# A change to a kernel

A Trainium2 kernel in raw Bass. Each change is traced through the code before it is run; then its result is given, and at the end why.

## The inputs

The reference program's inputs, by name, type and shape:

~~~text
L0_attn_u: float32 [4, 2048, 512]
L0_attn_a: float32 [512]
L0_attn_b: float32 [512]
L0_attn_c: float32 [512]
L0_attn_d: float32 [512]
L0_attn_gate_w: float32 [512, 512]
L0_attn_gate_b: float32 [512]
L0_attn_d_lr_u: float32 [512, 4]
L0_attn_d_lr_v: float32 [4, 512]
L0_ffn_gate_up_packed: int32 [2816, 64]
L0_ffn_gate_up_scales: float16 [4, 2816]
L0_ffn_down_packed: int32 [512, 176]
L0_ffn_down_scales: float16 [11, 512]
L0_c: float32 [4, 512]
L0_wmod: float32 [512, 3072]
~~~

## The kernel

This version passes the check below. Parts that the changes do not touch are left out, as marked.

~~~python
import numpy as np
import concourse.bass as bass
from concourse import mybir
from contextlib import ExitStack
F32 = mybir.dt.float32
F32R = mybir.dt.float32r
F16 = mybir.dt.float16
I32 = mybir.dt.int32
ALU = mybir.AluOpType
ACT = mybir.ActivationFunctionType
P = 128
def adaln_block_kernel(nc, u, a, b, c, d, gate_w, gate_b, d_lr_u, d_lr_v,
                       gu_packed, gu_scales, dn_packed, dn_scales, cond, wmod, out):
    NB, T, D = u.shape
    HID = gu_packed.shape[0] // 2
    RANK = d_lr_u.shape[1]
    NMOD = wmod.shape[1] // D
    TOK = 512
    NSUB = TOK // P
    TPB = T // TOK
    DC = D // P
    NCH = HID // P
    WPG = P // 8
    SHIFT_UP = 2.0 ** 14
    LN_EPS = 1e-5
    RMS_EPS = 1e-6
    SA, CA, GA, SB, CB, GB = range(6)
    xv = u.rearrange("b (j s p) d -> (b j) s p d", p=P, s=NSUB)
    ov = out.rearrange("b (j s p) d -> (b j) s p d", p=P, s=NSUB)
    ug_dram = nc.dram_tensor("ug_scratch", [NB * TPB, P, DC, TOK], F32).ap()
    xn_dram = nc.dram_tensor("xnew_scratch", [NB * TPB, NSUB, P, D], F32).ap()
    gb_dram = nc.dram_tensor("gb_scratch", [NB, D], F32).ap()
    with ExitStack() as ctx:
        def sb(name, shape, dt, scope=ctx):
            return scope.enter_context(nc.sbuf_tensor(name, shape, dt))
        def pb(name):
            return ctx.enter_context(nc.psum_tensor(name, [P, 512], F32))
        def sem(name):
            return ctx.enter_context(nc.semaphore(name))
        W1 = sb("gu_w1", [P, DC, 2 * HID], F32R)
        W2 = sb("gu_w2", [P, DC, 2 * HID], F32R)
        with ExitStack() as early:
            WG = sb("gate_wT", [P, DC, D], F32, early)
        WG2 = sb("gate_w2", [P, DC, D], F32R)
        with ExitStack() as shared:
            chan = sb("chan", [P, DC, TOK], F32, shared)
            rows = sb("rows", [P, DC, TOK], F32, shared)
        hT2 = sb("hT_2", [P, DC, TOK], F32R)
        hT1 = sb("hT_1", [P, DC, TOK], F32R)
        xb = sb("xb", [P, 2, D], F32)
        two = sb("two", [P, 2, D], F32)
        ugo = sb("ugo", [P, 2, TOK], F32)
        ident = sb("ident", [P, P], F32)
        vec = sb("vec", [P, 5, DC], F32)
# ... lines 55 to 68 left out
        rsP = sb("rsP", [P, 2, 2], F32)
        ssq = sb("ssq", [P, NSUB], F32)
        rms = sb("rms", [P, NSUB, 2], F32)
        consts = sb("consts", [P, 3], F32)
        k_pow = consts[:, 0:1]
# ... lines 74 to 77 left out
        bc_ = vecs[:, 2, :]
        dlr = vecs[:, 3, :]
        deff = vecs[:, 4, :]
        cT = sb("cT", [P, DC, NB], F32)
        crow, csig = xb[0:NB, 0, :], xb[0:NB, 1, :]
        with ExitStack() as early:
            wm = sb("wm", [P, 2, DC, D], F32, early)
            mrow = sb("mrow", [NB, NMOD * D], F32, early)
            mtmp = sb("mtmp", [NB, D], F32, early)
            at_end = (NCH * 2 * D - 2 * DC * D - NMOD * D - D - DC * TOK)
            sb("unused", [P, at_end], F32, early)
            chan_b = sb("chan_b", [P, DC, TOK], F32, early)
            gwr = chan_b
        V1 = sb("dn_w1", [P, NCH, D], F32R)
        V2 = sb("dn_w2", [P, NCH, D], F32R)
        with ExitStack() as early:
            gpk = sb("gu_words", [P, 2 * NCH, D // 8], I32, early)
            dpk = sb("dn_words", [P, DC, HID // 8], I32, early)
            scl = sb("scales", [P, 2, 2 * HID], F16, early)
            raw = sb("raw", [P, 2, 512], F32, early)
            nib = sb("nib", [P, 2 * HID], I32, early)
            ident16 = sb("ident16", [P, P], F16, early)
        X1 = sb("ffn_x1", [P, DC, TOK], F32R)
        X2 = sb("ffn_x2", [P, DC, TOK], F32R)
        S = sb("silu_up", [P, 2, TOK], F32)
        H1 = sb("h1", [P, 2, TOK], F32R)
        H2 = sb("h2", [P, TOK], F32R)
        WG1 = sb("gate_hi", [P, DC, D], F32R)
        gbB = sb("gb_rows", [P, D], F32)
        fin = [xb[:, 0, :], xb[:, 1, :], two[:, 0, :], two[:, 1, :]]
        bank = [pb("bank0"), pb("bank1")]
        gps = pb("gate_ps")
        ups = pb("up_ps")
        yps = [pb(f"y_ps{s}") for s in range(NSUB)]
        dq_banks = [ups] + yps[0:2]
        xT_banks = yps[2:4]
        NDQ = len(dq_banks)
        modps = gps
        S_ = {n: sem(n) for n in """
            cond_in vec_in lr_in gw_in gpk_in dpk_in ident_ok const_ok
            csig_ok silu_ok cT_mm cT_ok mod_mm mod_row modt_mm modt_ok mod_fix gb_saved
            gw_mm gw_ok gw_dve vec_tanh vec_fix
            dq_mm dq_top dq_nib dq_raw dq_w1 dq_w2
            a_stat a_mv a_eps a_rstd a_norm xT_mm hT_ok modA_ok gate_mm gate_sig ug_done
            h1a_ok h2a_ok hsum_ok g_hi g_lo um_done lr_mm lr_prod lr_sum d_eff d_tmp coef_ok
            p_first p_scan carry_ok p_mul yT_ok yT_mm x_new p_stat p_mv p_eps p_rstd p_norm hT2_mm modP_ok x_next
            x1_ok x2_ok g_mm u_mm sig_ok gs_ok h_ok h1_ok h2_ok d_mm
            y_mm sq_ok rms_a rms_ok y_used out_ok gb_in
        """.split()}
        wm_in = [sem(f"wm_in{i}") for i in range(2)]
        scl_in = [sem(f"scl_in{i}") for i in range(2)]
        xa_in = [sem(f"xa_in{i}") for i in range(NSUB)]
        xb_in = [sem(f"xb_in{i}") for i in range(2)]
        fin_in = [sem(f"fin_in{i}") for i in range(NSUB)]
        ug_out = [sem(f"ug_out{i}") for i in range(2)]
        ug_in = sem("ug_in")
        xn_out = [sem(f"xn_out{i}") for i in range(2)]
        y_out = [sem(f"y_out{i}") for i in range(NSUB)]
        START = 1
        STARTED = {"dve": [S_[k] for k in ("gs_ok", "h_ok", "y_used")],
                   "pool": [S_[k] for k in ("out_ok", "h2_ok")],
                   "pe": [S_[k] for k in ("y_mm", "d_mm")], "sp": y_out, "act": [S_["sq_ok"]]}
        def early_tile(m):
            return isinstance(m, int) and m < TPB
        def hT_of(m):
            return chan_b if early_tile(m) and m % 2 else chan
        def wide(j, with_a):
            return not with_a or j == TPB - 1
        def yo(s, j, with_a):
            return rows[:, s - 2, :] if s >= 2 and wide(j, with_a) else ugo[:, s % 2, :]
        def late(j, with_a):
            return () if j == TPB - 1 else (2, 3) if with_a else (3,)
        GROUPS = [("gu", g, 1) for g in range(DC)] + [("dn", c_, min(4, NCH - c_)) for c_ in range(0, NCH, 4)]
        FIXES = 4
        UNITS = []
        for gi, (kind, c0, nc_) in enumerate(GROUPS):
            if kind == "gu":
                UNITS += [(gi, o, min(4, 2 * NCH - o), kind, c0, P * o) for o in range(0, 2 * NCH, 4)]
            else:
                UNITS += [(gi, c_, DC, kind, c0 + c_, 0) for c_ in range(nc_)]
        NU = len(UNITS)
        FIRST_UNDER_END = NU - NCH + (NCH * D - DC * TOK) // D
        GROUP_END = [sum(1 for x in UNITS if x[0] <= gi) for gi in range(len(GROUPS))]
        def dq_blocks(uu):
            gi, b0, nb_, kind, ch, col = UNITS[uu]
            n_ = GROUPS[gi][2]
            v = nib[:, :].bitcast(F16)
            for i in range(nb_):
                blk = b0 + i if kind == "gu" else i * n_ + b0
                yield v[:, 2 * P * blk + 1:2 * P * (blk + 1):2]
        def dq_dst(uu, which):
            gi, b0, nb_, kind, ch, col = UNITS[uu]
            w = (W1, W2) if kind == "gu" else (V1, V2)
            return w[which][:, ch, col:col + P * nb_]
        MODS = [CA, SA, GA, GB, CB, SB]
        PROLOGUE = []
        todo, unpacked = list(range(NU)), set()
        def some(n_, may_unpack=True):
            steps = []
            while todo and len(steps) < n_:
                first = todo[0] == 0 or UNITS[todo[0]][0] != UNITS[todo[0] - 1][0]
                if first and UNITS[todo[0]][0] not in unpacked:
                    if not may_unpack:
                        break
                    unpacked.add(UNITS[todo[0]][0])
                    steps.append(("unpack", UNITS[todo[0]][0]))
                elif todo[0] >= FIRST_UNDER_END and ("gate", TPB - 1, DC - 1) not in PROLOGUE:
                    break
                else:
                    steps.append(("dq", todo.pop(0)))
            return steps
        MOD_STEPS = {0: [("mod", 2)], 1: [("fix", 2), ("modT", 2)], 2: [("mod", 3)], 3: [("fix", 3), ("mod", 4)],
                     4: [("modT", 4), ("mod", 5)], 5: [("modT", 5)]}
        PROLOGUE += [("xT", 0, s) for s in range(NSUB)] + some(2)
        for m in range(TPB):
            for e in range(DC):
                if m + 1 < TPB and m:
                    PROLOGUE += [("xT", m + 1, e)]
                PROLOGUE += some(1)
                if m == 0 and e == 0:
                    PROLOGUE += [("norm", 1, 0)]
                if m == 0 and e == 2:
                    PROLOGUE += [("norm", 1, 1)]
                if e == 0 and 1 < m + 1 < TPB:
                    PROLOGUE += [("norm", m + 1, 1)]
                if e == DC - 1 and m + 2 < TPB:
                    PROLOGUE += [("norm", m + 2, 0)]
                PROLOGUE += [("gate", m, e)] + MOD_STEPS.get(DC * m + e, [])
                if m == 0:
                    PROLOGUE += [("xT", 1, e)]
                PROLOGUE += some(1 + (m > 0 and e % 2), may_unpack=False)
        PROLOGUE += [("sum", 0)] + some(2) + [("deff", 0)]
        for e in range(DC):
            PROLOGUE += [("scan", e)] + some(1, may_unpack=False)
        PROLOGUE += [("yT", 0), ("yT", 1)] + some(1) + [("yT", 2)] + some(1) + [("hT2", 0), ("yT", 3)]
        PROLOGUE += some(2) + [("hT2", 1)] + some(1) + [("hT2", 2)] + some(1) + [("hT2", 3)] + some(2 * NU)
        MOD_T = [0, 1] + [x[1] for x in PROLOGUE if x[0] == "modT"]
        A_ORDER = [("xT", 0), ("xT", 1), ("xT", 2), ("xT", 3), ("gate", 0), ("gate", 1), ("gate", 2), ("gate", 3)]
        P_ORDER = [("yT", 0), ("yT", 1), ("yT", 2), ("hT2", 0), ("yT", 3), ("hT2", 1), ("hT2", 2), ("hT2", 3)]
        def freed(eng, piece, m, r, bt):
            kind, s = piece
            if kind == "xT":
                eng.wait_ge(S_["hT_ok"], 4 * m + s + 1)
            elif kind == "gate":
                eng.wait_ge(S_["gate_sig"], 4 * m + s + 1)
            elif kind == "lr":
                eng.wait_ge(S_["lr_prod"], bt + 1)
            elif kind == "yT":
                eng.wait_ge(S_["x_new"], 4 * r + s + 1)
            else:
                eng.wait_ge(S_["x_next"], 4 * r + s + 1)
        class Banks:
            def __init__(self, banks=bank):
                self.hist, self.banks = [], banks
            def take(self, eng, piece, m=None, r=None, bt=None):
                if len(self.hist) >= 2:
                    freed(eng, *self.hist[-2])
                if piece[0] == "lr":
                    self.hist[-2] = (piece, m, r, bt)
                    return self.banks[0]
                self.hist.append((piece, m, r, bt))
                return self.banks[(len(self.hist) - 1) % 2]
        def bank_of(piece, j, with_a):
            order = {"xT": A_ORDER, "gate": A_ORDER, "lr": [piece]}.get(piece[0], P_ORDER)
            return bank[order.index(piece) % 2]
        block = ctx.enter_context(nc.Block())
        @block.sync
        def _(sp):
            for first in STARTED["sp"]:
                sp.sem_inc(first, START)
            wmv = wmod.rearrange("(k p) (i d) -> i p k d", p=P, d=D)
            def load_mod(t):
                if t >= 2:
                    sp.wait_ge(S_["mod_mm"], t - 1)
                sp.dma_start(wm[:, t % 2, :, :], wmv[MODS[t]]).then_inc(wm_in[t % 2], 16)
            def load_scales(gi):
                kind, c0, n_ = GROUPS[gi]
                if gi >= 2:
                    sp.wait_ge(S_["dq_raw"], GROUP_END[gi - 2])
                if kind == "gu":
                    src, size = gu_scales[c0:c0 + 1, :], 2 * HID
                else:
                    src, size = dn_scales[c0:c0 + n_, :].rearrange("g o -> (g o)").unsqueeze(0), n_ * D
                sp.dma_start(scl[:, gi % 2, 0:size], src.broadcast_to([P, size])).then_inc(scl_in[gi % 2], 16)
            def load_x_attn(m, s):
                if early_tile(m):
                    if m:
                        sp.wait_ge(S_["xT_mm"], 4 * m + s - 3)
                elif s == 0:
                    sp.wait_ge(S_["gate_mm"], 4 * m)
                sp.dma_start(rows[:, s, :], xv[m, s, :, :]).then_inc(xa_in[s], 16)
            sp.dma_start(crow, cond).then_inc(S_["cond_in"], 16)
            load_x_attn(0, 0)
            load_x_attn(0, 1)
            load_mod(0)
            load_x_attn(0, 2)
            load_x_attn(0, 3)
            gsrc = gu_packed.rearrange("(c w j) k -> j w c k", w=WPG, j=8)
            for j in range(8):
                sp.dma_start(gpk[WPG * j:WPG * (j + 1), :, :], gsrc[j]).then_inc(S_["gpk_in"], 16)
            load_scales(0)
            load_mod(1)
            sp.dma_start(gwr[:, :, :], gate_w.rearrange("(c p) d -> p c d", p=P)).then_inc(S_["gw_in"], 16)
            with nc.allow_non_contiguous_dma(reason="small vectors by channel"):
                for i, v in enumerate((a, b, c, d, gate_b)):
                    sp.dma_start(vec[:, i, :], v.rearrange("(c p) -> p c", p=P)).then_inc(S_["vec_in"], 16)
                for c_ in range(DC):
                    sp.dma_start(lrv[:, c_, :], d_lr_v[:, P * c_:P * (c_ + 1)].rearrange("r p -> p r")
                                 ).then_inc(S_["lr_in"], 16)
            load_scales(1)
            load_mod(2)
            sp.dma_start(lru[:, :, :], d_lr_u.rearrange("(c p) r -> p c r", p=P)).then_inc(S_["lr_in"], 16)
            sp.dma_start(dpk[:, :, :], dn_packed.rearrange("(c p) k -> p c k", p=P)).then_inc(S_["dpk_in"], 16)
            def store_ug(m, e):
                sp.wait_ge(S_["ug_done"], 4 * m + e + 1)
                sp.dma_start(ug_dram[m, :, e, :], ugo[:, e % 2, :]).then_inc(ug_out[e % 2], 16)
            def load_ug(r, m):
                if m is not None:
                    sp.wait_ge(S_["ug_done"], 4 * m + 4)
                else:
                    sp.wait_ge(S_["x2_ok"], 4 * r)
                for k in range(2):
                    sp.wait_ge(ug_out[k], 32 * r + 32)
                sp.dma_start(chan[:, :, :], ug_dram[r, :, :, :]).then_inc(ug_in, 16)
            def load_x_prep(r, s, first):
                if s < 2:
                    if not first:
                        sp.wait_ge(S_["p_norm"], 4 * r)
                        sp.wait_ge(y_out[s], START + 16 * r - 16)
                        sp.wait_ge(xn_out[s % 2], 32 * r)
                else:
                    sp.wait_ge(xn_out[s % 2], 32 * r + 16)
                    sp.wait_ge(S_["p_norm"], 4 * r + s - 1)
                sp.dma_start(xb[:, s % 2, :], xv[r, s, :, :]).then_inc(xb_in[s % 2], 16)
            def store_x_new(r, s):
                sp.wait_ge(S_["x_new"], 4 * r + s + 1)
                sp.dma_start(xn_dram[r, s, :, :], xb[:, s % 2, :]).then_inc(xn_out[s % 2], 16)
            def load_x_final(n, s, r):
                if r is not None and s < 2:
                    sp.wait_ge(S_["p_norm"], 4 * r + s + 3)
                    sp.wait_ge(xn_out[s % 2], 32 * r + 32)
                elif r is not None:
                    sp.wait_ge(S_["hT2_mm"], 4 * r + s + 1)
                else:
                    sp.wait_ge(y_out[s], START + 16 * n)
                    sp.wait_ge(xn_out[s % 2], 32 * n + 32)
                sp.dma_start(fin[s], xn_dram[n, s, :, :]).then_inc(fin_in[s], 16)
            def store_out(n, s):
                sp.wait_ge(S_["out_ok"], START + 4 * n + s + 1)
                sp.dma_start(ov[n, s, :, :], fin[s]).then_inc(y_out[s], 16)
            def prep(r, m, first=False):
                load_ug(r, m)
                load_x_prep(r, 0, first)
                load_x_prep(r, 1, first)
                for s in range(NSUB):
                    store_x_new(r, s)
                    if s < 2:
                        load_x_prep(r, s + 2, first)
            for item in PROLOGUE:
                kind, q = item[0], item[1]
                if kind == "xT" and q < TPB - 1:
                    load_x_attn(q + 1, item[2])
                if kind == "mod" and q < NMOD - 1:
                    load_mod(q + 1)
                if kind == "modT" and q == 4:
                    sp.wait_ge(S_["mod_fix"], 2 * FIXES)
                    sp.dma_start(gb_dram, mrow[:, GB * D:(GB + 1) * D]).then_inc(S_["gb_saved"], 16)
                if kind == "gate":
                    store_ug(q, item[2])
                    if q == TPB - 1 and item[2] == 0:
                        load_ug(0, TPB - 2)
                if kind == "dq" and UNITS[q][1] == 0 and UNITS[q][0] + 1 < len(GROUPS) and UNITS[q][0] >= 1:
                    load_scales(UNITS[q][0] + 1)
                if kind == "sum":
                    load_x_prep(0, 0, True)
                    load_x_prep(0, 1, True)
            for s in range(NSUB):
                store_x_new(0, s)
                if s < 2:
                    load_x_prep(0, s + 2, True)
            def step(n, j, with_a, with_p):
                m, r = n + TPB, n + 1
                if j == 0:
                    if not isinstance(n, int) or n > 0:
                        sp.wait_ge(S_["out_ok"], START + 4 * n)
                    sp.wait_ge(S_["dq_w2"], NU)
                    sp.wait_ge(S_["gb_saved"], 16)
                    bt = n // TPB if isinstance(n, int) else (n_batch[0])
                    sp.dma_start(gbB[:, :], gb_dram[bt:bt + 1, :].broadcast_to([P, D]) if isinstance(bt, int)
                                 else gb_dram[bass.ds(bt, 1), :].broadcast_to([P, D])).then_inc(S_["gb_in"], 16)
                if with_a:
                    if j == 0:
                        for s in range(NSUB):
                            load_x_attn(m, s)
                    for e in range(DC):
                        store_ug(m, e)
                    if j < TPB - 1:
                        for s in range(NSUB):
                            load_x_attn(m + 1, s)
                if with_p:
                    prep(r, m if with_a else None, first=False)
                for s in range(NSUB):
                    load_x_final(n, s, r if with_p else None)
                for s in range(NSUB):
                    store_out(n, s)
            n_batch = [None]
            with sp.Fori(0, NB - 1) as bt:
                n_batch[0] = bt
                for j in range(TPB):
                    step(TPB * bt + j, j, True, True)
            for j in range(TPB):
                step(TPB * (NB - 1) + j, j, False, j < TPB - 1)
            for s in range(NSUB):
                sp.wait_ge(y_out[s], START + 16 * NB * TPB)
            sp.wait_ge(S_["gb_saved"], 16)
            for k in range(2):
                sp.wait_ge(xn_out[k], 32 * NB * TPB)
                sp.wait_ge(ug_out[k], 32 * NB * TPB)
        @block.gpsimd
        def _(pool):
            for first in STARTED["pool"]:
                pool.sem_inc(first, START)
            nc.gpsimd.memset(ident[:, :], 0.0).then_inc(S_["const_ok"], 1)
            nc.gpsimd.memset(k_pow[:, :], -0.5).then_inc(S_["const_ok"], 1)
            nc.gpsimd.memset(k_eps[:, 0:1], LN_EPS).then_inc(S_["const_ok"], 1)
            nc.gpsimd.memset(k_eps[:, 1:2], RMS_EPS * SHIFT_UP ** -2).then_inc(S_["const_ok"], 1)
            pool.wait_ge(S_["const_ok"], 4)
            nc.gpsimd.affine_select(out=ident[:, :], in_=ident[:, :], compare_op=ALU.not_equal, fill=1.0,
                                    base=0, pattern=[[-1, P]], channel_multiplier=1).then_inc(S_["ident_ok"], 1)
            pool.wait_ge(S_["ident_ok"], 1)
            nc.gpsimd.tensor_copy(ident16[:, :], ident[:, :]).then_inc(S_["ident_ok"], 1)
            def rstd(mv, rs, s, got, mid, done, idx):
                pool.wait_ge(S_[got], idx + 1)
                nc.gpsimd.tensor_tensor(rs[:, s % 2, 0:1], mv[:, s % 2, 1:2], k_eps[:, 0:1],
                                        ALU.add).then_inc(S_[mid], 1)
                pool.wait_ge(S_[mid], idx + 1)
                nc.gpsimd.tensor_tensor(rs[:, s % 2, 1:2], rs[:, s % 2, 0:1], k_pow[:, :],
                                        ALU.pow).then_inc(S_[done], 1)
            def rstd_a(m, s):
                rstd(mvA, rsA, s, "a_mv", "a_eps", "a_rstd", 4 * m + s)
            def rstd_p(r, s):
                rstd(mvP, rsP, s, "p_mv", "p_eps", "p_rstd", 4 * r + s)
            def final(n):
                for s in range(NSUB):
                    pool.wait_ge(S_["sq_ok"], START + 4 * n + s + 1)
                    nc.gpsimd.tensor_tensor(rms[:, s, 0:1], ssq[:, s:s + 1], k_eps[:, 1:2],
                                            ALU.add).then_inc(S_["rms_a"], 1)
                    pool.wait_ge(S_["rms_a"], 4 * n + s + 1)
                    nc.gpsimd.tensor_tensor(rms[:, s, 1:2], rms[:, s, 0:1], k_pow[:, :],
                                            ALU.pow).then_inc(S_["rms_ok"], 1)
            def dq_low(uu):
                pool.wait_ge(S_["dq_w1"], uu + 1)
                nc.gpsimd.tensor_tensor(dq_dst(uu, 1), raw[:, uu % 2, 0:P * UNITS[uu][2]], dq_dst(uu, 0).bitcast(F32),
                                        ALU.subtract).then_inc(S_["dq_w2"], 1)
            def chunk_h2(n, i):
                q = NCH * n + i
                pool.wait_ge(S_["h1_ok"], q + 1)
                if i:
                    pool.wait_ge(S_["d_mm"], START + (NCH - 1) * n + i)
                else:
                    pool.wait_ge(S_["y_mm"], START + 4 * n)
                nc.gpsimd.tensor_tensor(H2[:, :], S[:, i % 2, :], H1[:, i % 2, :].bitcast(F32),
                                        ALU.subtract).then_inc(S_["h2_ok"], 1)
            for s in range(NSUB):
                rstd_a(0, s)
            for item in PROLOGUE:
# ... lines 444 to 451 left out
                if item == ("hT2", 1):
                    rstd_p(0, NSUB - 1)
            for k in range(DC):
                pool.wait_ge(S_["g_hi"], k + 1)
                nc.gpsimd.tensor_tensor(WG2[:, k, :], WG[:, k, :], WG1[:, k, :].bitcast(F32),
                                        ALU.subtract).then_inc(S_["g_lo"], 1)
            def step(n, j, with_a, with_p):
                for i in range(NCH):
                    if with_a and i in (0, 1):
                        rstd_a(n + TPB, 2 * i)
                        rstd_a(n + TPB, 2 * i + 1)
                    for s in (late(j - 1, with_a) if i == 0 and j else ())[:-1]:
                        add_out(n - 1, s, j - 1, with_a)
                    chunk_h2(n, i)
                    if i == 0 and j:
                        add_out(n - 1, NSUB - 1, j - 1, with_a)
                    if with_a and i in (3, 4):
                        for e in (2 * i - 6, 2 * i - 5):
                            h_sum(n + TPB, e)
                    if with_p:
                        for s in {7: (0, 1), 8: (2,), 9: (3,)}.get(i, ()):
                            rstd_p(n + 1, s)
                final(n)
                for s in range(NSUB - len(late(j, with_a))):
                    add_out(n, s, j, with_a)
            def h_sum(m, e):
                pool.wait_ge(S_["h2a_ok"], 4 * (m - TPB) + e + 1)
                if e < 2:
                    pool.wait_ge(ug_out[e], 32 * m)
                    pool.wait_ge(S_["out_ok"], START + 4 * (m - TPB))
                else:
                    pool.wait_ge(ug_out[e % 2], 32 * m + 16)
                nc.gpsimd.tensor_tensor(ugo[:, e % 2, :], hT1[:, e, :].bitcast(F32),
                                        hT2[:, e, :].bitcast(F32), ALU.add
                                        ).then_inc(S_["hsum_ok"], 1)
            def add_out(n, s, j, with_a):
                pool.wait_ge(fin_in[s], 16 * n + 16)
                pool.wait_ge(S_["y_used"], START + 4 * n + s + 1)
                nc.gpsimd.tensor_tensor(fin[s], yo(s, j, with_a), fin[s], ALU.add).then_inc(S_["out_ok"], 1)
            with pool.Fori(0, NB - 1) as bt:
                for j in range(TPB):
# ... lines 493 to 496 left out
        def _(act):
            for first in STARTED["act"]:
                act.sem_inc(first, START)
            def batch_cols(dst, rows, bt, done):
                for i, row in enumerate(rows):
                    src = modT[:, bass.ds(bt, 1), row, :] if not isinstance(bt, int) else modT[:, bt:bt + 1, row, :]
                    ins = nc.scalar.activation(dst[:, i:i + 1, :], src, ACT.Copy)
                ins.then_inc(S_[done], 1)
                act.wait_ge(S_[done], bt + 1)
# ... lines 506 to 518 left out
            def gate_sig(m, e):
                act.wait_ge(S_["gate_mm"], 4 * m + e + 1)
                if e < 2:
                    if isinstance(m, int):
# ... lines 523 to 531 left out
            def h_evac(r, s, j_r, ffn_before):
                if j_r == 0 and s == 0:
                    batch_cols(modP, (SB, CB), bt_of(r), "modP_ok")
                act.wait_ge(S_["hT2_mm"], 4 * r + s + 1)
                src = bank_of(("hT2", s), 0, True)
                for c_ in range(DC):
                    ins = nc.scalar.activation(chan[:, c_, P * s:P * (s + 1)], src[:, P * c_:P * (c_ + 1)],
                                               ACT.Identity, bias=modP[:, 0, c_:c_ + 1], scale=modP[:, 1, c_:c_ + 1])
                ins.then_inc(S_["x_next"], 1)
            def split_x(r, c_, ffn_before):
                if c_ == 0:
                    act.wait_ge(S_["x_next"], 4 * r + 4)
                    if ffn_before:
                        act.wait_ge(S_["u_mm"], NCH * r)
                nc.scalar.activation(X1[:, c_, :], chan[:, c_, :], ACT.Copy).then_inc(S_["x1_ok"], 1)
            def chunk_sig(n, i):
                q = NCH * n + i
                act.wait_ge(S_["g_mm"], q + 1)
                act.wait_ge(S_["h2_ok"], START + (q - 1 if i else q))
                if i == 1:
                    act.wait_ge(S_["sq_ok"], START + 4 * n)
                nc.scalar.activation(S[:, i % 2, :], gps[:, :], ACT.Sigmoid, scale=SHIFT_UP).then_inc(S_["sig_ok"], 1)
            def chunk_h1(n, i):
                q = NCH * n + i
                act.wait_ge(S_["h_ok"], START + q + 1)
                if i == 0:
                    act.wait_ge(S_["y_mm"], START + 4 * n)
                else:
                    act.wait_ge(S_["d_mm"], START + (NCH - 1) * n + i - 1)
                nc.scalar.activation(H1[:, i % 2, :], S[:, i % 2, :], ACT.Copy).then_inc(S_["h1_ok"], 1)
            def final(n):
                act.wait_ge(S_["h2_ok"], START + NCH * n + NCH - 1)
                for s in range(NSUB):
                    act.wait_ge(S_["y_mm"], START + 4 * n + s + 1)
                    if s:
                        act.wait_ge(S_["sq_ok"], START + 4 * n + s)
                    nc.scalar.activation(S[:, 1, :], yps[s][:, :], ACT.Square, scale=float(D) ** -0.5,
                                         accum_out=ssq[:, s:s + 1]).then_inc(S_["sq_ok"], 1)
            cur = {}
            def bt_of(t):
                return t // TPB if isinstance(t, int) else cur["bt"] + 1
            act.wait_ge(S_["cond_in"], 16)
            nc.scalar.activation(csig, crow, ACT.Sigmoid).then_inc(S_["csig_ok"], 1)
            act.wait_ge(S_["cT_mm"], 1)
            nc.scalar.activation(cT[:, :, :], bank[0][:, 0:DC * NB].rearrange("p (c b) -> p c b", b=NB),
                                 ACT.Copy).then_inc(S_["cT_ok"], 1)
            def mod(t):
                i = MODS[t]
                act.wait_ge(S_["mod_mm"], t + 1)
                dst, src = mrow[:, D * i:D * (i + 1)], modps[0:NB, :]
                if i in (SB, CB):
                    dst = dst.rearrange("b (c j w) -> b c w j", j=8, w=WPG)
                    src = src.rearrange("b (c w j) -> b c w j", j=8, w=WPG)
                nc.scalar.activation(dst, src, ACT.Identity,
                                     bias=1.0 if i in (CA, CB) else 0.0).then_inc(S_["mod_row"], 1)
            def mod_T(t):
                act.wait_ge(S_["modt_mm"], MOD_T.index(t) + 1)
                nc.scalar.activation(modT[:, :, MODS[t], :],
                                     modps[:, 0:DC * NB].rearrange("p (c b) -> p b c", b=NB),
                                     ACT.Copy).then_inc(S_["modt_ok"], 1)
            def dq(uu):
                if uu == GROUP_END[DC - 1] and uu < FIRST_UNDER_END:
                    act.wait_ge(S_["gb_saved"], 16)
                if uu == FIRST_UNDER_END:
                    act.wait_ge(S_["ug_done"], 4 * TPB)
                    act.wait_ge(S_["xT_mm"], 4 * TPB)
                act.wait_ge(S_["dq_raw"], uu + 1)
                nc.scalar.activation(dq_dst(uu, 0), raw[:, uu % 2, 0:P * UNITS[uu][2]],
                                     ACT.Copy).then_inc(S_["dq_w1"], 1)
            mod(0)
            mod_T(0)
            mod(1)
            mod_T(1)
            for k in range(DC):
                act.wait_ge(S_["gw_mm"], k + 1)
                nc.scalar.activation(WG[:, k, :], bank[k % 2][:, :], ACT.Copy).then_inc(S_["gw_ok"], 1)
            act.wait_ge(S_["vec_in"], 80)
            nc.scalar.activation(aa[:, :], vec[:, 0, :], ACT.Tanh).then_inc(S_["vec_tanh"], 1)
            act.wait_ge(S_["modt_ok"], 2)
            for item in PROLOGUE:
                kind, q = item[0], item[1]
                if kind == "xT":
                    x_evac(q, item[2], q, None)
                elif kind == "gate":
                    gate_sig(q, item[2])
                elif kind == "dq":
                    dq(q)
                elif kind == "mod":
                    mod(q)
                elif kind == "modT":
                    mod_T(q)
                elif kind == "hT2":
                    if q == 0:
                        act.wait_ge(S_["modt_ok"], len(MOD_T))
                    h_evac(0, q, 0, False)
            act.wait_ge(S_["dq_w2"], NU)
            for c_ in range(DC):
                split_x(0, c_, False)
            act.wait_ge(S_["gate_mm"], 4 * TPB)
            for k in range(DC):
                nc.scalar.activation(WG1[:, k, :], WG[:, k, :], ACT.Copy).then_inc(S_["g_hi"], 1)
            def split_h(m):
                act.wait_ge(S_["hT_ok"], 4 * m + 4)
                for k in range(DC):
                    nc.scalar.activation(hT1[:, k, :], chan[:, k, :], ACT.Copy).then_inc(S_["h1a_ok"], 1)
            def step(n, j, with_a, with_p):
                m, r = n + TPB, n + 1
                for i in range(NCH):
                    chunk_sig(n, i)
                    chunk_h1(n, i)
                    if with_a:
                        if i in (1, 2):
                            for s in (2 * i - 2, 2 * i - 1):
                                x_evac(m, s, j, 4 * n + 4)
                        if i == 2:
                            split_h(m)
                        if i in (3, 4):
                            for e in (2 * i - 6, 2 * i - 5):
                                gate_sig(m, e)
                    if with_p:
                        for s in {8: (0,), 9: (1,), 10: (2, 3)}.get(i, ()):
                            h_evac(r, s, (j + 1) % TPB, True)
                if with_p:
                    for c_ in range(DC):
                        split_x(r, c_, True)
                final(n)
            with act.Fori(0, NB - 1) as bt:
                cur["bt"] = bt
                for j in range(TPB):
                    step(TPB * bt + j, j, True, True)
            for j in range(TPB):
                step(TPB * (NB - 1) + j, j, False, j < TPB - 1)
        @block.vector
        def _(dve):
            for first in STARTED["dve"]:
                dve.sem_inc(first, START)
            def norm_rows(m, h):
                s0 = 2 * h
                k = 4 * m + s0
                dve.wait_ge(S_["a_norm"], k)
                dve.wait_ge(S_["a_mv"], k)
                dve.wait_ge(xa_in[s0], 16 * m + 16)
                nc.vector.bn_stats(stat[:, 0, :], rows[:, s0, :]).then_inc(S_["a_stat"], 1)
                dve.wait_ge(xa_in[s0 + 1], 16 * m + 16)
                dve.wait_ge(S_["a_stat"], k + 1)
                nc.vector.bn_stats(stat[:, 1, :], rows[:, s0 + 1, :]).then_inc(S_["a_stat"], 1)
                nc.vector.bn_aggr(mvA[:, 0, :], stat[:, 0, :]).then_inc(S_["a_mv"], 1)
                dve.wait_ge(S_["a_stat"], k + 2)
                norm_a(m, s0)
                nc.vector.bn_aggr(mvA[:, 1, :], stat[:, 1, :]).then_inc(S_["a_mv"], 1)
                norm_a(m, s0 + 1)
            def norm_a(m, s):
                k = 4 * m + s
                dve.wait_ge(S_["a_rstd"], k + 1)
                nc.vector.tensor_scalar(rows[:, s, :], rows[:, s, :], mvA[:, s % 2, 0:1], rsA[:, s % 2, 1:2],
                                        ALU.subtract, ALU.mult).then_inc(S_["a_norm"], 1)
            def gated(m, e, j):
                k = 4 * m + e
                dve.wait_ge(S_["gate_sig"], k + 1)
                if early_tile(m):
                    if k >= 2:
                        dve.wait_ge(ug_out[e % 2], 32 * m + 16 * (e // 2))
                    h_ = hT_of(m)[:, e, :]
                else:
                    dve.wait_ge(S_["hsum_ok"], k - 4 * TPB + 1)
                    h_ = ugo[:, e % 2, :]
                nc.vector.scalar_tensor_tensor(out=ugo[:, e % 2, :], in0=h_, scalar=1.0,
                                               in1=two[:, e % 2, :], op0=ALU.mult, op1=ALU.mult,
                                               accum_out=usum[:, e, j:j + 1]).then_inc(S_["ug_done"], 1)
            def u_total(bt, m):
                dve.wait_ge(S_["ug_done"], 4 * m + 4)
                nc.vector.reduce_sum(umean[:, :], usum[:, :, :], mybir.AxisListType.X).then_inc(S_["um_done"], 1)
            def new_coef(bt):
                dve.wait_ge(S_["lr_in"], 16 * (1 + DC))
                dve.wait_ge(S_["lr_mm"], bt + 1)
                by_rank = bank_of(("lr", 0), 0, True)[:, 0:RANK].unsqueeze(1).broadcast_to([P, DC, RANK])
                nc.vector.tensor_tensor(lrp[:, :, :], by_rank, lrv[:, :, :], ALU.mult).then_inc(S_["lr_prod"], 1)
                dve.wait_ge(S_["lr_prod"], bt + 1)
                nc.vector.reduce_sum(dlr[:, :], lrp[:, :, :], mybir.AxisListType.X).then_inc(S_["lr_sum"], 1)
# ... lines 711 to 754 left out
            def scan_floor(r, e):
                if isinstance(r, int):
                    return 4 * min(r + TPB, NB * TPB) if r else 4 * TPB
                return 4 * (r + TPB)
            def add_x(r, s, after=None):
                k = 4 * r + s
# ... lines 761 to 773 left out
            def aggr_p(r, s):
                nc.vector.bn_aggr(mvP[:, s % 2, :], stat[:, 2 + s % 2, :]).then_inc(S_["p_mv"], 1)
# ... lines 776 to 790 left out
            def split_x(r, c_):
                dve.wait_ge(S_["x1_ok"], 4 * r + c_ + 1)
                nc.vector.tensor_tensor(X2[:, c_, :], chan[:, c_, :], X1[:, c_, :].bitcast(F32),
                                        ALU.subtract).then_inc(S_["x2_ok"], 1)
            def chunk_h(n, i, between=None):
                q = NCH * n + i
                s_ = S[:, i % 2, :]
                dve.wait_ge(S_["sig_ok"], q + 1)
                nc.vector.scalar_tensor_tensor(out=s_, in0=gps[:, :], scalar=SHIFT_UP, in1=s_,
                                               op0=ALU.mult, op1=ALU.mult).then_inc(S_["gs_ok"], 1)
                if between is not None:
                    between()
                dve.wait_ge(S_["u_mm"], q + 1)
                dve.wait_ge(S_["gs_ok"], START + q + 1)
                nc.vector.scalar_tensor_tensor(out=s_, in0=ups[:, :], scalar=SHIFT_UP, in1=s_,
                                               op0=ALU.mult, op1=ALU.mult).then_inc(S_["h_ok"], 1)
            def split_h(m):
                for k in range(DC):
                    dve.wait_ge(S_["h1a_ok"], 4 * (m - TPB) + k + 1)
                    nc.vector.tensor_tensor(hT2[:, k, :], chan[:, k, :], hT1[:, k, :].bitcast(F32),
                                            ALU.subtract).then_inc(S_["h2a_ok"], 1)
            def final(n, bt, j, with_a, subs):
                for s in subs:
                    if s == 0:
                        dve.wait_ge(S_["gb_in"], 16 * bt + 16)
                        dve.wait_ge(S_["out_ok"], START + 4 * n)
                    if s < 2:
                        done = min(n + 1 + TPB, NB * TPB) if isinstance(n, int) else n + 1 + TPB
                        dve.wait_ge(ug_out[s], 32 * done)
                    elif not wide(j, with_a):
                        dve.wait_ge(S_["out_ok"], START + 4 * n + s - 1)
                    elif with_a:
                        dve.wait_ge(S_["gate_mm"], 4 * (n + 1 + TPB))
                    dve.wait_ge(S_["rms_ok"], 4 * n + s + 1)
                    nc.vector.scalar_tensor_tensor(out=yo(s, j, with_a), in0=yps[s][:, :], scalar=rms[:, s, 1:2],
# ... lines 826 to 828 left out
            def bt_of(t):
                return t // TPB if isinstance(t, int) else cur["bt_" + str(cur["which"])]
            dve.wait_ge(S_["csig_ok"], 1)
            nc.vector.tensor_tensor(csig, csig, crow, ALU.mult).then_inc(S_["silu_ok"], 1)
# ... lines 833 to 842 left out
            def mod_fix(k, row):
                g_ = mrow[:, D * row:D * (row + 1)]
                dve.wait_ge(S_["mod_row"], MODS.index(row) + 1)
                nc.vector.tensor_scalar(mtmp[:, :], g_, 0.0, 2.0, ALU.is_ge, ALU.mult).then_inc(S_["mod_fix"], 1)
                dve.wait_ge(S_["mod_fix"], FIXES * k + 1)
                nc.vector.tensor_scalar(mtmp[:, :], mtmp[:, :], 1.0, None, ALU.subtract).then_inc(S_["mod_fix"], 1)
                nc.vector.scalar_tensor_tensor(out=g_, in0=g_, scalar=-1.0, in1=g_,
                                               op0=ALU.mult, op1=ALU.max).then_inc(S_["mod_fix"], 1)
                dve.wait_ge(S_["mod_fix"], FIXES * k + 3)
                nc.vector.scalar_tensor_tensor(out=g_, in0=g_, scalar=0.25, in1=mtmp[:, :],
                                               op0=ALU.max, op1=ALU.mult).then_inc(S_["mod_fix"], 1)
                dve.wait_ge(S_["mod_fix"], FIXES * (k + 1))
# ... lines 855 to 923 left out
            def step(n, j, bt, with_a, with_p):
                m, r = n + TPB, n + 1
                cur["bt_p"] = bt + 1 if j == TPB - 1 else bt
                for i in range(NCH):
                    if i == 0 and j:
                        rest = late(j - 1, with_a)
                        chunk_h(n, i, between=lambda: final(n - 1, bt, j - 1, with_a, rest[:1]))
                        final(n - 1, bt, j - 1, with_a, rest[1:])
                    else:
                        chunk_h(n, i)
                    if with_a:
                        if i in (0, 1):
                            norm_rows(m, i)
                        if i == 2:
                            split_h(m)
                        if i in (3, 4):
                            for e in (2 * i - 6, 2 * i - 5):
                                gated(m, e, j)
                        if i == 4 and j == TPB - 1:
                            u_total(bt + 1, m)
                        if i == 5 and j == TPB - 1:
                            new_coef(bt + 1)
                    if with_p:
                        turns = {5: (0,), 6: (1, 2, 3)} if j == TPB - 1 else {5: (0, 1), 6: (2, 3)}
                        for e in turns.get(i, ()):
                            scan(r, e, (j + 1) % TPB)
                        if i == 7:
                            add_x(r, 0)
                            add_x(r, 1, after=0)
                            norm_p(r, 0, after=1)
                        if i == 8:
                            add_x(r, 2)
                            norm_p(r, 1, after=2)
                        if i == 9:
                            add_x(r, 3)
                            norm_p(r, 2, after=3)
                            norm_p(r, 3)
                if with_p:
                    for c_ in range(DC):
                        split_x(r, c_)
                final(n, bt, j, with_a, range(NSUB - len(late(j, with_a))))
            with dve.Fori(0, NB - 1) as bt:
                for j in range(TPB):
# ... lines 967 to 970 left out
        def _(pe):
            for first in STARTED["pe"]:
                pe.sem_inc(first, START)
            def attn_T(bk, m, s):
                dst = bk.take(pe, ("xT", s), m=m)
                pe.wait_ge(S_["a_norm"], 4 * m + s + 1)
                for c_ in range(DC):
                    ins = nc.tensor.transpose(dst[:, P * c_:P * (c_ + 1)], rows[:, s, P * c_:P * (c_ + 1)], ident[:, :])
                ins.then_inc(S_["xT_mm"], 1)
            def gate(bk, m, e):
# ... lines 981 to 986 left out
                else:
# ... lines 988 to 995 left out
                    for k in range(DC):
                        if e == 0:
                            pe.wait_ge(S_["h2a_ok"], 4 * (m - TPB) + k + 1)
                        ins = nc.tensor.matmul(dst[:, :], WG1[:, k, P * e:P * (e + 1)], hT2[:, k, :],
                                               start=False, stop=(k == DC - 1))
                ins.then_inc(S_["gate_mm"], 1)
            def low_rank(bk, bt):
                dst = bk.take(pe, ("lr", 0), bt=bt)
                pe.wait_ge(S_["um_done"], bt + 1)
                for k in range(DC):
                    ins = nc.tensor.matmul(dst[:, 0:RANK], umean[:, k:k + 1].broadcast_to([P, P]), lru[:, k, :],
                                           start=(k == 0), stop=(k == DC - 1))
                ins.then_inc(S_["lr_mm"], 1)
            def y_T(bk, r, s):
                dst = bk.take(pe, ("yT", s), r=r)
                pe.wait_ge(S_["yT_ok"], 4 * r + 4)
                for e in range(DC):
                    ins = nc.tensor.transpose(dst[:, P * e:P * (e + 1)], chan[:, e, P * s:P * (s + 1)], ident[:, :])
                ins.then_inc(S_["yT_mm"], 1)
            def h_T(bk, r, s):
                dst = bk.take(pe, ("hT2", s), r=r)
                pe.wait_ge(S_["p_norm"], 4 * r + s + 1)
                for c_ in range(DC):
                    ins = nc.tensor.transpose(dst[:, P * c_:P * (c_ + 1)], two[:, s % 2, P * c_:P * (c_ + 1)], ident[:, :])
                ins.then_inc(S_["hT2_mm"], 1)
            def piece(bk, p, n, bt):
                kind, s = p
                if kind == "xT":
                    attn_T(bk, n + TPB, s)
                elif kind == "gate":
                    gate(bk, n + TPB, s)
                elif kind == "lr":
                    low_rank(bk, bt + 1)
                elif kind == "yT":
                    y_T(bk, n + 1, s)
                else:
                    h_T(bk, n + 1, s)
# ... lines 1033 to 1045 left out
            def down(n, i):
                q = NCH * n + i
                pe.wait_ge(S_["h1_ok"], q + 1)
                if i == 0:
                    pe.wait_ge(S_["y_used"], START + 4 * n)
                for s in range(NSUB):
                    for v in (V1, V2):
                        nc.tensor.matmul(yps[s][:, :], H1[:, i % 2, P * s:P * (s + 1)], v[:, i, :],
                                         start=(i == 0 and v is V1), stop=False)
                pe.wait_ge(S_["h2_ok"], START + q + 1)
                for s in range(NSUB):
                    ins = nc.tensor.matmul(yps[s][:, :], H2[:, P * s:P * (s + 1)], V1[:, i, :],
                                           start=False, stop=(i == NCH - 1))
# ... lines 1059 to 1068 left out
            def mod(t):
                if t >= 1:
                    pe.wait_ge(S_["mod_row"], t)
                prior = [x for x in MOD_T if x < t]
                if prior:
                    pe.wait_ge(S_["modt_ok"], MOD_T.index(prior[-1]) + 1)
                pe.wait_ge(wm_in[t % 2], 16 * (t // 2) + 16)
                for k in range(DC):
                    ins = nc.tensor.matmul(modps[0:NB, :], cT[:, k, :], wm[:, t % 2, k, :],
                                           start=(k == 0), stop=(k == DC - 1))
                ins.then_inc(S_["mod_mm"], 1)
            def mod_T(t):
                i = MODS[t]
                pe.wait_ge(S_["mod_row"], t + 1)
                if i == GA:
                    pe.wait_ge(S_["mod_fix"], FIXES)
                for c_ in range(DC):
                    ins = nc.tensor.transpose(modps[:, NB * c_:NB * (c_ + 1)],
                                              mrow[:, D * i + P * c_:D * i + P * (c_ + 1)], ident[0:NB, 0:NB])
                ins.then_inc(S_["modt_mm"], 1)
# ... lines 1089 to 1092 left out
            mod_T(1)
            pe.wait_ge(S_["gw_in"], 16)
            for k in range(DC):
                if k >= 2:
                    pe.wait_ge(S_["gw_ok"], k - 1)
                for e in range(DC):
                    ins = nc.tensor.transpose(bank[k % 2][:, P * e:P * (e + 1)], gwr[:, e, P * k:P * (k + 1)],
                                              ident[:, :])
                ins.then_inc(S_["gw_mm"], 1)
            pe.wait_ge(S_["gw_ok"], DC)
            def dq(uu):
                gi, b0, nb_, kind, ch, col = UNITS[uu]
                if uu >= NDQ:
                    pe.wait_ge(S_["dq_raw"], uu - NDQ + 1)
                pe.wait_ge(S_["dq_nib"], gi + 1)
                dst = dq_banks[uu % NDQ][:, :].bitcast(F16)
                for i, blk in enumerate(dq_blocks(uu)):
                    ins = nc.tensor.transpose(dst[:, P * i:P * (i + 1)], blk, ident16[:, :])
                ins.then_inc(S_["dq_mm"], 1)
# ... lines 1112 to 1132 left out
            SLOT = {1: [("xT", 0), ("xT", 1)], 2: [("xT", 2), ("xT", 3)], 3: [("gate", 0), ("gate", 1)],
# ... lines 1134 to 1136 left out
            def wanted(p, j, with_a, with_p):
                kind = p[0]
                if kind in ("xT", "gate"):
                    return with_a
                if kind == "lr":
                    return with_a and j == TPB - 1
                return with_p
            def step(bk, n, j, bt, with_a, with_p):
                for i in range(NCH):
                    q = NCH * n + i
                    pe.wait_ge(S_["gs_ok"], START + q)
                    project(gps, P * i, n, i == 0, "g_mm")
                    pe.wait_ge(S_["h_ok"], START + q)
                    project(ups, HID + P * i, n, i == 0, "u_mm")
                    ps = [p for p in SLOT.get(i, []) if wanted(p, j, with_a, with_p)]
                    before = 2 if i == NCH - 1 else 1
                    for p in ps[:before]:
                        piece(bk, p, n, bt)
                    if i:
                        down(n, i - 1)
                    for p in ps[before:]:
                        piece(bk, p, n, bt)
                down(n, NCH - 1)
# ... lines 1160 to 1167 left out
_INS = ['L0_attn_u', 'L0_attn_a', 'L0_attn_b', 'L0_attn_c', 'L0_attn_d', 'L0_attn_gate_w', 'L0_attn_gate_b',
        'L0_attn_d_lr_u', 'L0_attn_d_lr_v', 'L0_ffn_gate_up_packed', 'L0_ffn_gate_up_scales',
        'L0_ffn_down_packed', 'L0_ffn_down_scales', 'L0_c', 'L0_wmod']
def kernel(**inputs):
# ... lines 1172 to 1177 left out
    for name in _INS:
        a = _np.ascontiguousarray(inputs[name])
        arrays[f"in_{name}_dram"] = a
        args.append(nc.dram_tensor(f"in_{name}_dram", a.shape, _mybir.dt.from_np(a.dtype), kind="ExternalInput").ap())
    shape = tuple(inputs['L0_attn_u'].shape)
    args.append(nc.dram_tensor("out_0_dram", shape, _mybir.dt.from_np(_np.dtype('float32')), kind="ExternalOutput").ap())
    adaln_block_kernel(nc, *args)
    r = _run(nc, [arrays], core_ids=[0])
    return r.results[0]["out_0_dram"]
~~~

## The check

Each version is built for the chip and then run in the instruction-level simulator with its race detector on. The run must end, and the outputs must be finite and agree with the reference within bounds. A version can fail by a data race, a semaphore race, a deadlock, NaN or inf, wrong values, a read of memory that it has not written, or a refusal by the build. The simulator fills memory that was never written with NaN and refuses most reads of bytes that still belong to an earlier tile.

## Change 1, to the kernel above

~~~diff
--- before.py
+++ after.py
@@ -144,7 +144,7 @@
         def wide(j, with_a):
             return not with_a or j == TPB - 1
         def yo(s, j, with_a):
-            return rows[:, s - 2, :] if s >= 2 and wide(j, with_a) else ugo[:, s % 2, :]
+            return rows[:, s, :] if s >= 2 and wide(j, with_a) else ugo[:, s % 2, :]
         def late(j, with_a):
             return () if j == TPB - 1 else (2, 3) if with_a else (3,)
         GROUPS = [("gu", g, 1) for g in range(DC)] + [("dn", c_, min(4, NCH - c_)) for c_ in range(0, NCH, 4)]
@@ -272,12 +272,12 @@
             load_mod(0)
             load_x_attn(0, 2)
             load_x_attn(0, 3)
+            load_mod(1)
+            sp.dma_start(gwr[:, :, :], gate_w.rearrange("(c p) d -> p c d", p=P)).then_inc(S_["gw_in"], 16)
             gsrc = gu_packed.rearrange("(c w j) k -> j w c k", w=WPG, j=8)
             for j in range(8):
                 sp.dma_start(gpk[WPG * j:WPG * (j + 1), :, :], gsrc[j]).then_inc(S_["gpk_in"], 16)
             load_scales(0)
-            load_mod(1)
-            sp.dma_start(gwr[:, :, :], gate_w.rearrange("(c p) d -> p c d", p=P)).then_inc(S_["gw_in"], 16)
             with nc.allow_non_contiguous_dma(reason="small vectors by channel"):
                 for i, v in enumerate((a, b, c, d, gate_b)):
                     sp.dma_start(vec[:, i, :], v.rearrange("(c p) -> p c", p=P)).then_inc(S_["vec_in"], 16)
@@ -366,9 +366,6 @@
                     sp.dma_start(gbB[:, :], gb_dram[bt:bt + 1, :].broadcast_to([P, D]) if isinstance(bt, int)
                                  else gb_dram[bass.ds(bt, 1), :].broadcast_to([P, D])).then_inc(S_["gb_in"], 16)
                 if with_a:
-                    if j == 0:
-                        for s in range(NSUB):
-                            load_x_attn(m, s)
                     for e in range(DC):
                         store_ug(m, e)
                     if j < TPB - 1:
@@ -630,6 +627,9 @@
             act.wait_ge(S_["gate_mm"], 4 * TPB)
             for k in range(DC):
                 nc.scalar.activation(WG1[:, k, :], WG[:, k, :], ACT.Copy).then_inc(S_["g_hi"], 1)
+            def load_rows(m, subs):
+                for s in subs:
+                    nc.scalar.dma_start(rows[:, s, :], xv[m, s, :, :]).then_inc(xa_in[s], 16)
             def split_h(m):
                 act.wait_ge(S_["hT_ok"], 4 * m + 4)
                 for k in range(DC):
@@ -637,7 +637,13 @@
             def step(n, j, with_a, with_p):
                 m, r = n + TPB, n + 1
                 for i in range(NCH):
+                    if with_a and j == 0 and i == 0:
+                        act.wait_ge(S_["gate_mm"], 4 * m)
+                        load_rows(m, (0, 1))
                     chunk_sig(n, i)
+                    if with_a and j == 0 and i == 1:
+                        act.wait_ge(S_["out_ok"], START + 4 * n)
+                        load_rows(m, (2, 3))
                     chunk_h1(n, i)
                     if with_a:
                         if i in (1, 2):
~~~

### Trace

1. The diff, in order.
 - `yo`: for wide tiles, s = 2, 3 now go to `rows[:, 2]` and `rows[:, 3]` instead of slots 0 and 1.
 - SP start: `load_mod(1)` and the `gwr` load move ahead of the eight `gpk` loads and `load_scales(0)`; semaphores `wm_in[1]`, `gw_in`.
 - SP `step`: the j == 0 loads of `rows` for tile m are removed, together with their wait `gate_mm >= 4m`.
 - ACT: new `load_rows`, a DMA into `rows[:, s]` incrementing `xa_in[s]` by 16.
 - ACT `step`, j == 0: at i = 0, wait `gate_mm >= 4m` and load slots 0, 1; at i = 1, after `chunk_sig`, wait `out_ok >= START + 4n` and load slots 2, 3.

2. Aliases of `rows`. `chan` and `rows` are allocated in `shared`, which closes before `hT2` and `hT1` are allocated. `hT2` and `hT1` have the same shapes and 4-byte dtypes, so `hT2` lies on `chan` and `hT1` lies on `rows`. The accesses to order against a load are therefore the norms, the PE transposes, the `hT1` writes by ACT, the `hT1` reads by PE, DVE and Pool, and the wide y tiles.

3. SP start. `load_mod(1)` has t = 1 and no wait; `load_scales(0)` has none either. Consumers wait `wm_in[1] >= 16`, `gw_in >= 16`, and the scale semaphores by value. `gwr` is `chan_b`, in the V1/V2 region, while the packed words are allocated after V1/V2, so the two loads touch different bytes. Only the issue order moves.

4. Is the load of slots 0, 1 ordered after the earlier use of those bytes? On the first trip bt = 0, n = 0, m = TPB, and the wait is `gate_mm >= 4*TPB`. The last prologue gate follows the last prologue xT transposes on PE, and those waited for `a_norm`. The Trainium skill states that MATMULs start and complete in program order, and a transpose is a matmul. Early tiles take `hT_of`, and no printed line writes `hT1` in the prologue. The first load closes.

5. On a later trip, bt = 1 and n = TPB, so m = 2*TPB. The previous tile m-1 filled `hT1` in step n-1. `gate_mm >= 4m` covers the gate matmuls of m-1. Does it cover Pool's `h_sum(m-1, 0)` and `h_sum(m-1, 1)`, which read `hT1[:, 0]` and `hT1[:, 1]`? By itself it does not: h_sum increments `hsum_ok`, which PE gates need not await.

6. The missing edge must come from ACT's own earlier waits. In step n-1, DVE `gated` waits `hsum_ok >= k - 4*TPB + 1` at i = 3, 4. Only later, at i = 8 and 9, does DVE issue `norm_p` for r = n. PE `h_T` waits `p_norm >= 4r + s + 1`, and ACT's `h_evac` waits `hT2_mm >= 4r + s + 1` in the same step. Hence all four h_sums are finished before ACT leaves step n-1. These are standalone `wait_ge` calls in one sequencer's stream, so the following DMA issue cannot pass them. DVE's `split_h` reads of `hT1` precede `gated` on DVE, and ACT's `hT1` writes were awaited there through `h1a_ok`. The edge exists.

7. Do wide y tiles still use slots 0, 1? `yo` now uses only `rows[:, 2]` and `rows[:, 3]`, while its non-wide form uses `ugo`. In step n-1, j = TPB-1, DVE `final` writes slots 2, 3 after `gate_mm >= 4*((n-1) + 1 + TPB)` = 4m, the end of tile m-1's gates. Pool h_sums for slots 2, 3 were awaited by `gated` before. Loading slots 0, 1 while `add_out` still reads slots 2, 3 touches different bytes.

8. Slots 2, 3. `late(TPB-1, True)` is empty, so all four `add_out` calls of n-1 occur in step n-1. They bring `out_ok` to START + 4n, which is the exact value ACT awaits. Both the DVE write and the Pool read of slots 2, 3 are complete by then. For n = 0 the wait asks only for START, and there is no wide tile earlier.

9. The tail has `with_a` False, so every j is wide. `late` is (3,) except at the last j. For tile n, `final` with s = 0 waits `out_ok >= START + 4n`, covering `add_out(n-1, 3)`, before DVE reaches s = 2 or 3. With at least one loop trip, no row load for a further tile follows the last trip: step j = TPB-1 of the loop has no `load_x_attn(m + 1)`. The first tail step also comes after the earlier `gate_mm` wait on DVE. No overlap arises.

10. Semaphore `xa_in[s]` now has two issuers. The load for tile m from ACT follows the consumed load of m-1: norm_rows waited `16*(m-1) + 16`, then PE, then `gate_mm`. The SP load for m+1 in step j = 0 comes after `store_ug(m, e)` and `gate_mm >= 4(m+1)`, which implies norms of all four slots of m. Thus only one load per semaphore is in flight, and a full 16 means data landed. `16m + 16` cannot be met by another increment.

11. What else did the removed SP wait protect? Its neighbours are the `gbB` load, which keeps `out_ok`, `dq_w2` and `gb_saved`, and `store_ug`, with its own `ug_done` wait. SP's m+1 loads have `gate_mm` of their own. Nothing is left exposed.

12. Could ACT now block in a cycle? At i = 0, `gate_mm >= 4m` needs only PE work of step n-1, i = 3 and 4. DVE `norm_rows(m, 0)` and Pool `rstd_a` follow the load that ACT has issued. At i = 1, `chunk_sig(n, 1)` goes first, and its `h2_ok` threshold is START + NCH*n, already reached in step n-1. Then `out_ok >= START + 4n` needs DVE and Pool finals of n-1, which need ACT `final(n-1)` (done), PE `y_mm` of n-1, SP stores and final loads of n-1. None needs step n of ACT. The load precedes `chunk_h1(n, 1)` and `x_evac`, so Pool's i = 1 `rstd_a` is supplied. No cycle.

13. Legality. ACT is a HWDGE issuer; the copy is fp32 to fp32, 128 partitions, HBM to SBUF, using ACT's own loop register in `xv[m, s]`. `rows` and `xv` are in scope. There is no added allocation. `x_evac`, `gate` and `gate_sig` are partly left out, but the orders above do not depend on their unseen lines.

14. The riskiest access is ACT's load of `rows[:, 0]` and `rows[:, 1]` over `hT1`, since `gate_mm` alone does not cover Pool's h_sums. It is closed by `act.wait_ge(S_["hT2_mm"], 4 * r + s + 1)`, following DVE's `hsum_ok` wait. For slots 2, 3, `out_ok >= START + 4n` closes it. No fault was found, so a pass is forecast, with residual risk in the partly unseen lines.

Verdict before the run: it passes the check (chance of passing: 87 in 100).

### Result

The version passed the check.

## Why change 1 passed

A near version failed with a data race:

~~~text
RaceCondition: Single-core race (core 0)
WRITE(rows) without proper synchronization with prior op READ(rows) which is Pool instruction #261, but this WRITE is only synchronized with Pool instructions through #250. The current op is SDMA packets on HWDGE queue of Activation (qActDynamicHW) engines 0,1,2,3,4,5,6,7,8,9,10,11,12,13,14,15 (#2 on engine 0).
Prior Instruction I-1831 :  PL TensorTensor wait:S[y_used]>=R[Pool_tmp_1613] out=[dt.float32@two_set:[[1024, 128], [1, 512]]] in=[dt.float32@rows_set:[[2048, 128], [1, 512]], dt.float32@two_set:[[1024, 128], [1, 512]]] op=AluOpType.add  update:S[out_ok]++1
[cut]
~~~

From that version to this one:

~~~diff
--- before.py
+++ after.py
@@ -145,5 +145,5 @@
             return not with_a or j == TPB - 1
         def yo(s, j, with_a):
-            return rows[:, s - 2, :] if s >= 2 and wide(j, with_a) else ugo[:, s % 2, :]
+            return rows[:, s, :] if s >= 2 and wide(j, with_a) else ugo[:, s % 2, :]
         def late(j, with_a):
             return () if j == TPB - 1 else (2, 3) if with_a else (3,)
@@ -264,5 +264,5 @@
                     if m:
                         sp.wait_ge(S_["xT_mm"], 4 * m + s - 3)
-                elif s in (0, 2):
+                elif s == 0:
                     sp.wait_ge(S_["gate_mm"], 4 * m)
                 sp.dma_start(rows[:, s, :], xv[m, s, :, :]).then_inc(xa_in[s], 16)
@@ -367,7 +367,4 @@
                                  else gb_dram[bass.ds(bt, 1), :].broadcast_to([P, D])).then_inc(S_["gb_in"], 16)
                 if with_a:
-                    if j == 0:
-                        for s in (2, 3):
-                            load_x_attn(m, s)
                     for e in range(DC):
                         store_ug(m, e)
@@ -631,4 +628,7 @@
             for k in range(DC):
                 nc.scalar.activation(WG1[:, k, :], WG[:, k, :], ACT.Copy).then_inc(S_["g_hi"], 1)
+            def load_rows(m, subs):
+                for s in subs:
+                    nc.scalar.dma_start(rows[:, s, :], xv[m, s, :, :]).then_inc(xa_in[s], 16)
             def split_h(m):
                 act.wait_ge(S_["hT_ok"], 4 * m + 4)
@@ -637,10 +637,12 @@
             def step(n, j, with_a, with_p):
                 m, r = n + TPB, n + 1
-                if with_a and j == 0:
-                    act.wait_ge(S_["gate_mm"], 4 * m)
-                    for s in range(2):
-                        nc.scalar.dma_start(rows[:, s, :], xv[m, s, :, :]).then_inc(xa_in[s], 16)
                 for i in range(NCH):
+                    if with_a and j == 0 and i == 0:
+                        act.wait_ge(S_["gate_mm"], 4 * m)
+                        load_rows(m, (0, 1))
                     chunk_sig(n, i)
+                    if with_a and j == 0 and i == 1:
+                        act.wait_ge(S_["out_ok"], START + 4 * n)
+                        load_rows(m, (2, 3))
                     chunk_h1(n, i)
                     if with_a:
~~~

The place most easily broken is the reload of `rows` after a wide step, while Pool may still be reading y tiles there in `add_out`. The wait `gate_mm >= 4 * m` covers PE's use of the bytes, not those Pool reads.

In the near version `yo` returned `rows[:, s - 2, :]`, so y tiles 2 and 3 lay in slots 0 and 1, and ACT loaded those slots after `gate_mm` alone. Its message names the pair: a WRITE of `rows` from ACT's DMA queue against a Pool add reading `rows` and writing `two`, #261, with synchronization only through #250. Since `fin[2]` and `fin[3]` are the tiles in `two`, that add is s = 2 or 3.

Here `yo` returns `rows[:, s, :]`, so the early load of slots 0 and 1 misses the y tiles. Slots 2 and 3 wait for `out_ok` at `START + 4 * n`. Because `late(TPB - 1, True)` is `()`, all four adds of tile n-1 belong to step n-1, and that count includes them.

The original kernel kept the y tiles in slots 0 and 1, but SP waited for the same `out_ok` value before its j == 0 loads. The deciding rule, a count that includes the last reader before the overwrite, comes from the code and the message.

The trace in hindsight. The forecast was right. Steps 7 and 8 decided it: slots 0 and 1 no longer hold y tiles, and `START + 4n` includes all four adds of n-1.

Step 6 is false in "Only later, at i = 8 and 9, does DVE issue `norm_p`": `norm_p(r, 0, after=1)` stands at i = 7, so the turns are 7, 8 and 9. They still follow `gated` at i = 3 and 4, so the order survives. That step also rests on `norm_p`, whose body is left out.

The near version's run confirms that `gate_mm` does not cover Pool's adds. The pass settles the `h_sum` and cycle doubts for the simulator; a chip was not run.

To carry over. When a reload of a reused buffer moves to another engine's queue, list the last readers of each slot under every alias, and check that the new queue's waits count each of them. If only some slots wait for a reader, check which slots that reader's tiles actually occupy.
